# A change to a kernel

A Trainium2 kernel in raw Bass. Each change is traced through the code before it is run; then its result is given, and at the end why.

## The reference

~~~python
import numpy as np
import jax
import jax.numpy as jnp
def _softmax(x, axis=-1):
    return jax.nn.softmax(x, axis=axis)
def _gelu(x):
    return jax.nn.gelu(x, approximate=True)
def _silu(x):
    return jax.nn.silu(x)
def _sigmoid(x):
    return jax.nn.sigmoid(x)
def _layernorm(x, axis=-1, eps=1e-05):
    m = jnp.mean(x, axis=axis, keepdims=True)
    v = jnp.var(x, axis=axis, keepdims=True)
    return (x - m) / jnp.sqrt(v + eps)
def _scatter_add(tgt, idx, src, axis=0):
    return tgt.at[idx].add(src)
def _segment_sum(src, seg, n):
    return jax.ops.segment_sum(src, seg, n)
kernel_name = 'mk_cond_resid_d2_seqx_r8_14b6c7'
def setup_inputs(seed: int=0):
    np.random.seed(seed)
    _w = jnp.asarray
    def _rec_inputs():
        import jax
        import jax.numpy as jnp
        _rk = jax.random.key(seed)
        x = -0.000125 + 0.9999 * jax.random.normal(jax.random.fold_in(_rk, 1), (64, 32, 512), jnp.float32)
        _lenS = 32 - jax.random.randint(jax.random.fold_in(_rk, 7), (64,), 0, max(1, 32 // 4) + 1, jnp.int32)
        _lenS2 = 32 - jax.random.randint(jax.random.fold_in(_rk, 8), (64,), 0, max(1, 32 // 4) + 1, jnp.int32)
        itok_B_6_15 = jax.random.randint(jax.random.fold_in(_rk, 11), (64,), 6, 16, jnp.int32)
        itok_B_3_7 = jax.random.randint(jax.random.fold_in(_rk, 12), (64,), 3, 8, jnp.int32)
        return (x, itok_B_6_15, itok_B_3_7)
    x, itok_B_6_15, itok_B_3_7 = _rec_inputs()
    def _L0_cond_setup():
        import jax, jax.numpy as jnp
        import numpy as np
        B, S, D_IN, D_OUT = (4, 256, 512, 512)
        RANK, MAX_LORAS = (16, 32)
        key = jax.random.key(seed)
        ks = jax.random.split(key, 6)
        x = jax.random.normal(ks[0], (B, S, D_IN), dtype=jnp.float32)
        adapter_ids = jax.random.randint(ks[1], (B,), 0, MAX_LORAS)
        base_weight = jax.random.normal(ks[2], (D_OUT, D_IN), dtype=jnp.float32) * D_IN ** (-0.5)
        base_bias = jax.random.normal(ks[3], (D_OUT,), dtype=jnp.float32) * 0.01
        lora_A_w = jax.random.normal(ks[4], (MAX_LORAS, RANK, D_IN), dtype=jnp.float32) * D_IN ** (-0.5)
        lora_B_w = jax.random.normal(ks[5], (MAX_LORAS, D_OUT, RANK), dtype=jnp.float32) * RANK ** (-0.5)
        return {'x': x, 'adapter_ids': adapter_ids, 'base_weight': base_weight, 'base_bias': base_bias, 'lora_A_w': lora_A_w, 'lora_B_w': lora_B_w}
    _L0_cond_all = _L0_cond_setup()
    _L0_cond_in = {k: v for k, v in _L0_cond_all.items() if k in ('base_weight', 'base_bias', 'lora_A_w', 'lora_B_w')}
    del _L0_cond_all
    def _L1_cond_setup():
        import jax, jax.numpy as jnp
        import numpy as np
        RANK = 16
        ALPHA = 16.0
        SCALING = ALPHA / RANK
        N_ADAPTERS = 8
        IN_F = 512
        OUT_F = 512
        BATCH = 4
        SEQ = 256
        key = jax.random.key(seed)
        kx, ka, kb, ki = jax.random.split(key, 4)
        x = jax.random.normal(kx, (BATCH, SEQ, IN_F), dtype=jnp.float32)
        A = jax.random.normal(ka, (N_ADAPTERS, OUT_F, RANK), dtype=jnp.float32) * 0.02
        B = jax.random.normal(kb, (N_ADAPTERS, RANK, IN_F), dtype=jnp.float32) * 0.02
        adapter_ids = jax.random.randint(ki, (BATCH,), 0, N_ADAPTERS, dtype=jnp.int32)
        return {'x': x, 'A': A, 'B': B, 'adapter_ids': adapter_ids}
    _L1_cond_all = _L1_cond_setup()
    _L1_cond_in = {k: v for k, v in _L1_cond_all.items() if k in ('A', 'B')}
    del _L1_cond_all
    return {'x': x, 'itok_B_6_15': itok_B_6_15, 'itok_B_3_7': itok_B_3_7, 'L0_cond_base_weight': _L0_cond_in['base_weight'], 'L0_cond_base_bias': _L0_cond_in['base_bias'], 'L0_cond_lora_A_w': _L0_cond_in['lora_A_w'], 'L0_cond_lora_B_w': _L0_cond_in['lora_B_w'], 'L1_cond_A': _L1_cond_in['A'], 'L1_cond_B': _L1_cond_in['B']}
def reference(x, itok_B_6_15, itok_B_3_7, L0_cond_base_weight, L0_cond_base_bias, L0_cond_lora_A_w, L0_cond_lora_B_w, L1_cond_A, L1_cond_B):
    import jax
    import jax.numpy as jnp
    def _L0_cond_ref(x, adapter_ids, base_weight, base_bias, lora_A_w, lora_B_w):
        import jax, jax.numpy as jnp
        import numpy as np
        B, S, D_IN, D_OUT = (4, 256, 512, 512)
        RANK, MAX_LORAS = (16, 32)
        result = jnp.einsum('bsd,od->bso', x, base_weight) + base_bias
        A = lora_A_w[adapter_ids]
        Bw = lora_B_w[adapter_ids]
        h = jnp.einsum('bsd,brd->bsr', x, A)
        lora_out = jnp.einsum('bsr,bor->bso', h, Bw)
        result = result + lora_out
        return result.astype(x.dtype)
    def _L1_cond_ref(x, A, B, adapter_ids):
        import jax, jax.numpy as jnp
        import numpy as np
        RANK = 16
        ALPHA = 16.0
        SCALING = ALPHA / RANK
        N_ADAPTERS = 8
        IN_F = 512
        OUT_F = 512
        BATCH = 4
        SEQ = 256
        B_sel = B[adapter_ids]
        A_sel = A[adapter_ids]
        Bx = jnp.einsum('bni,bri->bnr', x, B_sel)
        out = jnp.einsum('bnr,bor->bno', Bx, A_sel)
        return out * SCALING
    x = x + _L0_cond_ref(x, itok_B_6_15, L0_cond_base_weight, L0_cond_base_bias, L0_cond_lora_A_w, L0_cond_lora_B_w)
    x = x + _L1_cond_ref(x, L1_cond_A, L1_cond_B, itok_B_3_7)
    return x
_drawn_inputs = setup_inputs
def setup_inputs(seed=0):
    import zlib
    import numpy as np
    out = dict(_drawn_inputs(seed))
    spreads = {}
    factors = {'L0_cond_base_bias': 8.0}
    for name, (base, spread) in spreads.items():
        noise = np.random.default_rng([zlib.crc32(name.encode()), seed]).standard_normal(out[name].shape)
        drawn = base * np.exp(spread * noise) if base else spread * noise
        out[name] = jnp.asarray(drawn.astype(out[name].dtype))
    for name, factor in factors.items():
        out[name] = (out[name] * factor).astype(out[name].dtype)
    return out
~~~

## The kernel

This version passes the check below. Parts that the changes do not touch are left out, as marked.

~~~python
from contextlib import ExitStack
import concourse.bass as bass
from concourse import mybir
F32 = mybir.dt.float32
F32R = mybir.dt.float32r
I32 = mybir.dt.int32
U32 = mybir.dt.uint32
ALU = mybir.AluOpType
ACT = mybir.ActivationFunctionType
P = 128
B, S, D = 64, 32, 512
R = 16
N0, N1 = 32, 8
C = D // P
NB = P // S
NBLK = B * S // P
SLOTS = 3
X_SLOTS = 3
WARM_UPS = 6
FILLERS = 2
L0, L1 = 0, 1
HI, LO = 0, 1
GROUPS = (N0 + N1) * R // P
G_COL, BB_COL = D, D + P
ROW = BB_COL + 4
X_GROUPS = ((0, 1), (1, 2), (2, 3), (3, 4), (4, 6), (6, 8), (8, 12), (12, 16))
GATHERS = 4
ROW_BLOCKS = 3
def two_lora_layers(nc, x, ids0, ids1, weight, bias, lora_a, lora_b, l1_a, l1_b, out):
# ... lines 30 to 33 left out
    with ctx:
        def sb(name, shape, dtype=F32):
            return ctx.enter_context(nc.sbuf_tensor(name, shape, dtype))
        def sem(name):
            return ctx.enter_context(nc.semaphore(name))
# ... lines 39 to 42 left out
        a_rows = sb("a_rows", [P, C, D])
# ... lines 44 to 55 left out
        b1_cols = sb("b1_cols", [P, C, P])
        bw_by_rank = sb("bw_by_rank", [P, R, P])
        a1_by_rank = sb("a1_by_rank", [P, R, P])
        row_ends = sb("row_ends", [P, GROUPS, ROW - D])
        ids_all_f = sb("ids_all_f", [P, 2, NBLK, NB])
        rank_mask = sb("rank_mask", [P, 2, NB])
        row_of_rank = sb("row_of_rank", [P, 2, NB], I32)
        row_of_rank_f = sb("row_of_rank_f", [P, 2, NB])
        row_terms = sb("row_terms", [P, NBLK, 2, NB])
        row_sums = sb("row_sums", [P, NBLK])
        rows = sb("rows", [P, NBLK], U32)
        bias_b1_terms = sb("bias_b1_terms", [P, D])
        gathered_rows = sb("gathered_rows", [P, GATHERS, ROW])
        xt = sb("xt", [P, X_SLOTS, C, 2, P], F32R)
        up_rows = sb("up_rows", [P, 2, 2, D], F32R)
        g_sel = sb("g_sel", [P, 2, NB, 2, R])
        u_own = sb("u_own", [P, P])
        u_sel = sb("u_sel", [P, 2, 2, P], F32R)
        warm = sb("warm", [P, P])
        y = sb("y", [P, SLOTS, D])
        psum = ctx.enter_context(nc.psum_tensor("psum", [P, 8, D], F32))
        banks = [psum[:, i, :] for i in range(8)]
        HALF = D // 2
        SLOT_BANK = (3, 5, 1)
        U, XT = banks[0], banks[7]
        u_blocks = U[:, P:2 * P]
        u_now = U[:, 0:P]
        W_LEFT, D_AT, U_AT = (0, P), (P + D, 0), ((1, HALF), (0, 0))
        def bank_of(k, half):
            return banks[SLOT_BANK[k % SLOTS] + half]
        def products(k):
            at, left = SLOT_BANK[k % SLOTS], W_LEFT[k % 2]
            return psum[:, at:at + 2, left:left + HALF]
        def u_of(k):
            half, left = U_AT[k % 2]
            return bank_of(k, half)[:, left:left + P]
        by_rank_dram = nc.dram_tensor("by_rank", (GROUPS * P, ROW), F32, kind="Internal").ap()
        ids_in, ids_all_in, a_in, bw_in = sem("ids_in"), sem("ids_all_in"), sem("a_in"), sem("bw_in")
        w_in = [sem(f"w_in_{oc}") for oc in range(C)]
        a1_in, b1_in, bias_in = sem("a1_in"), sem("b1_in"), sem("bias_in")
        table_stored = sem("table_stored")
        x_loaded = [sem(f"x_loaded_{g}") for g in range(len(X_GROUPS))]
        gathered = [sem(f"gathered_{s}") for s in range(GATHERS)]
        y_stored = [sem(f"y_stored_{s}") for s in range(SLOTS)]
        pool_step, zeros_ready = sem("pool_step"), sem("zeros_ready")
        ident_ready, masks_ready = sem("ident_ready"), sem("masks_ready")
        bw_by_rank_ready, a1_by_rank_ready = sem("bw_by_rank_ready"), sem("a1_by_rank_ready")
        rows_step, rows_ready, warm_ready = sem("rows_step"), sem("rows_ready"), sem("warm_ready")
        a1_zeroed = sem("a1_zeroed")
        filled, act_drained, dve_drained = sem("filled"), sem("act_drained"), sem("dve_drained")
        w_plus, ids_f_ready = sem("w_plus"), sem("ids_f_ready")
        w_chunked = [sem(f"w_chunked_{oc}") for oc in range(C)]
        bias_b1_step, bias_b1_ready = sem("bias_b1_step"), sem("bias_b1_ready")
        xt_filled, u_filled, gh_filled, out_filled = sem("xt_filled"), sem("u_filled"), sem("gh_filled"), sem("out_filled")
        xt_hi_ready, xt_lo_ready = sem("xt_hi_ready"), sem("xt_lo_ready")
        sel0_ready, sel1_ready = sem("sel0_ready"), sem("sel1_ready")
        up_hi_ready, up_ready = sem("up_hi_ready"), sem("up_ready")
        g_ready = sem("g_ready")
        u_blocks_ready, u_own_ready = sem("u_blocks_ready"), sem("u_own_ready")
        u_hi_ready, u_ready = sem("u_hi_ready"), sem("u_ready")
        y_ready = sem("y_ready")
        FILL_BANK = {"b1": 0, "w0": 1, "w1": 2, "w2": 5, "w3": 6, "c1": 4, "bw0": 0, "bw1": 1, "bw2": 2,
                     "bw3": 5, "g": 6, "a0": 1, "a1": 2, "a2": 5, "a3": 0}
        FILLS = list(FILL_BANK)
        ACT_DRAINS = ["w0", "w1", "w2", "w3", "c1", "g", "a0", "a1", "a2", "a3"]
        DVE_DRAINS = ["b1", "w0", "w1", "w2", "w3", "bw0", "bw1", "bw2", "bw3", "c1", "a0", "a1", "a2", "a3"]
        def fill_of(name):
            return banks[FILL_BANK[name]]
        def wait_filled(engine, name):
            engine.wait_ge(filled, FILLS.index(name) + 1)
        def wait_drained(engine, name):
            if name in ACT_DRAINS:
                engine.wait_ge(act_drained, ACT_DRAINS.index(name) + 1)
            if name in DVE_DRAINS:
                engine.wait_ge(dve_drained, DVE_DRAINS.index(name) + 1)
        def chunk(rows_of, c):
            return rows_of.rearrange("p (m c) -> p c m", c=C)[:, c, :]
        def x_group(k):
            return [g for g, (first, end) in enumerate(X_GROUPS) if first <= k < end][0]
        def store_by_rank(queue, by_rank_part, n, row, c):
            view = by_rank_dram[row:row + n * R, c * P:(c + 1) * P].rearrange("(n r) o -> n r o", r=R)
            step = P // n
            queue.dma_start(view, by_rank_part[bass.ds(c * step // C, n, step=step), :, :]).then_inc(table_stored, 16)
        block = ctx.enter_context(nc.Block())
        @block.sync
        def _(sp):
            def load_x(group):
                first, end = X_GROUPS[group]
                if first < ROW_BLOCKS:
                    sp.dma_start(x_rows[:, first, :], x_blocks[first, :, :]).then_inc(x_loaded[group], 16)
                    return
                for g in range(P // S):
                    sp.dma_start(x_squares[g * S:(g + 1) * S, first * NB:end * NB, :],
                                 x_squares_of[g, :, first * NB:end * NB, :]).then_inc(x_loaded[group], 16)
# ... lines 150 to 152 left out
                sp.dma_start(w_rows[:, oc, :], w_view[:, oc, :]).then_inc(w_in[oc], 16)
            load_x(0)
            sp.dma_start(bw_rows[:, :, :], lora_b.rearrange("n (c p) r -> (n c) p r", p=P)).then_inc(bw_in, 16)
            sp.dma_start(a_rows[:, :, :], lora_a.rearrange("(g n) r d -> (n r) g d", g=C)).then_inc(a_in, 16)
            load_x(1)
            sp.wait_ge(a1_zeroed, 1)
            sp.dma_start(a1_rows[bass.ds(0, N1 * C, step=P // (N1 * C)), :, :],
                         l1_a.rearrange("n (c p) r -> (n c) p r", p=P)).then_inc(a1_in, 16)
            load_x(2)
            for layer, ids_of in ((L0, ids0), (L1, ids1)):
                sp.dma_start(ids_all[:, layer, :, :].rearrange("p k b -> p (k b)"),
                             ids_of.rearrange("(a k) -> a k", a=1).to_broadcast([P, B])).then_inc(ids_all_in, 16)
            sp.dma_start(bias_all[:, :], bias.rearrange("(a n) -> a n", a=1).to_broadcast([P, D])).then_inc(bias_in, 16)
            sp.wait_ge(bw_by_rank_ready, 2)
            for c in range(C):
                store_by_rank(sp, bw_by_rank, N0, 0, c)
            sp.wait_ge(a1_by_rank_ready, 2)
            for c in range(C):
                store_by_rank(sp, a1_by_rank, N1, N0 * R, c)
            sp.wait_ge(zeros_ready, 2)
            sp.wait_ge(bias_b1_ready, 1)
            wait_drained(sp, "g")
            sp.dma_start(by_rank_dram.rearrange("(g p) c -> p g c", p=P)[:, :, D:ROW], row_ends[:, :, :]).then_inc(table_stored, 16)
            load_x(3)
            for k in range(NBLK - 1):
                if k in (0, 1, 3, 6):
                    load_x(4 + (0, 1, 3, 6).index(k))
                sp.wait_ge(y_ready, k + 1)
                sp.dma_start(out_blocks[k, :, :], y[:, k % SLOTS, :]).then_inc(y_stored[k % SLOTS], 16)
# ... lines 182 to 189 left out
        def adapters_of(engine, k, layer):
            _, values = nc.values_load_multi_w_load_instructions(
                ids[0:1, layer, k * NB:(k + 1) * NB], engines=[engine.engine], min_val=0,
                max_val=(N0, N1)[layer] - 1,
                skip_runtime_bounds_check_because="the inputs index the adapter tables")
            return values
        @block.gpsimd
        def _(pool):
# ... lines 198 to 217 left out
                nc.gpsimd.affine_select(out=g_sel[:, s, :, :, :], in_=g_sel[:, s, :, :, :],
                                        compare_op=ALU.not_equal, fill=1.0, base=0, pattern=[[-1, P]],
                                        channel_multiplier=1).then_inc(masks_ready, 1)
            nc.gpsimd.memset(row_ends[:, :, BB_COL - D:ROW - D], 0.0).then_inc(zeros_ready, 1)
            nc.gpsimd.tensor_copy(row_ends[:, GROUPS - 1, 0:P], ident[:, :]).then_inc(zeros_ready, 1)
            pool.wait_ge(w_plus, C)
            nc.gpsimd.tensor_copy(w_chunks[:, C - 1, :, :],
# ... lines 225 to 255 left out
                                    in1=row_terms[:, :, L0, 1:2], op=ALU.add).then_inc(rows_step, 1)
            pool.wait_ge(rows_step, 8)
            nc.gpsimd.tensor_copy(rows[:, :], row_sums[:, :]).then_inc(rows_ready, 1)
            def gather(k):
                if k >= GATHERS:
                    pool.wait_ge(up_ready, k - GATHERS + 1)
                    pool.wait_ge(g_ready, k - GATHERS + 1)
                    pool.wait_ge(u_own_ready, k - GATHERS + 1)
                nc.gpsimd.indirect_dma_start(out=gathered_rows[:, k % GATHERS, :], out_offset=None, in_=by_rank_dram[:, :],
                                             in_offset=bass.IndirectOffsetOnAxis(ap=rows[:, k:k + 1], axis=0),
                                             ).then_inc(gathered[k % GATHERS], 16)
            def g_select(k):
                n1 = adapters_of(pool, k, L1)
                pool.wait_ge(gathered[k % GATHERS], 16 * (k // GATHERS) + 16)
                if k >= 2:
                    pool.wait_ge(gh_filled, k - 1)
                for b in range(NB):
                    last = nc.gpsimd.tensor_tensor(
                        out=g_sel[:, k % 2, b, L1, :], in0=gathered_rows[:, k % GATHERS, bass.ds(n1[b] * R + G_COL, R)],
                        in1=batch_mask[:, b, 0:R], op=ALU.mult)
                last.then_inc(g_ready, 1)
            def up_low(k):
                pool.wait_ge(up_hi_ready, k + 1)
                nc.gpsimd.tensor_tensor(out=up_rows[:, k % 2, LO, :], in0=gathered_rows[:, k % GATHERS, 0:D],
                                        in1=up_rows[:, k % 2, HI, :], op=ALU.subtract).then_inc(up_ready, 1)
            pool.wait_ge(rows_ready, 1)
            pool.wait_ge(ids_in, 32)
            pool.wait_ge(masks_ready, 4)
            pool.wait_ge(table_stored, (2 * C + 1) * 16)
            gather(0)
            gather(1)
            gather(2)
            for k in range(NBLK):
                g_select(k)
                up_low(k)
                if k + 3 < NBLK:
                    gather(k + 3)
        HALVES = ((HI, HI), (HI, LO), (LO, HI))
        @block.tensor
        def _(pe):
            pe.wait_ge(warm_ready, 1)
            def keep_warm(n):
                for _ in range(n):
                    nc.tensor.matmul(XT[:, 0:P], warm[:, :], warm[:, :], start=True, stop=True)
            keep_warm(WARM_UPS)
            pe.wait_ge(ident_ready, 1)
            def w_fill(oc):
                pe.wait_ge(w_plus, oc + 1)
                for c in range(C):
                    last = nc.tensor.transpose(fill_of(f"w{oc}")[:, c * P:(c + 1) * P],
                                               chunk(w_rows[:, oc, :], c), ident[:, :])
                last.then_inc(filled, 1)
            def c1_part(oc):
                pe.wait_ge(w_chunked[oc], 1)
                for c in range(C):
                    last = nc.tensor.matmul(fill_of("c1")[:, c * P:(c + 1) * P], w_chunks[:, oc, c, :], b1_cols[:, oc, :],
                                            start=(oc == 0 and c == 0), stop=(oc == C - 1), skip_group_check=True)
                if oc == C - 1:
                    last.then_inc(filled, 1)
            def base(k, chunks, halves=range(2)):
                left = W_LEFT[k % 2]
                regions = [(left, left + HALF, P), (left, left + HALF, P + HALF)]
                at_half, at = U_AT[k % 2]
                start = min(at, left)
                regions[at_half] = (start, start + HALF + P, min(D_AT[k % 2], P + at_half * HALF))
                for c in chunks:
                    for n, (x_part, w_part) in enumerate(HALVES):
                        for half in halves:
                            start, end, col = regions[half]
                            last = nc.tensor.matmul(bank_of(k, half)[:, start:end], xt[:, k % X_SLOTS, c, x_part, :],
                                                    wd[:, w_part, c, col:col + end - start],
                                                    start=(c == 0 and n == 0), stop=(c == C - 1 and n == 2))
                if C - 1 in chunks and U_AT[k % 2][0] in halves:
                    last.then_inc(u_filled, 1)
            def x_fill(k):
                if k >= 1:
                    pe.wait_ge(xt_lo_ready, k)
                pe.wait_ge(x_loaded[x_group(k)], 16)
                for c in range(C):
                    last = nc.tensor.transpose(XT[:, c * P:(c + 1) * P], chunk(x_rows[:, k, :], c), ident[:, :])
                last.then_inc(xt_filled, 1)
            def wait_x(k):
                pe.wait_ge(xt_hi_ready, k + 1)
                pe.wait_ge(xt_lo_ready, k + 1)
            def wait_d(k):
                pe.wait_ge(sel0_ready, k + 1)
                pe.wait_ge(sel1_ready, k + 1)
            def wait_slot(k):
                if k >= SLOTS:
                    pe.wait_ge(y_ready, k - SLOTS + 1)
            def add_gh(k):
                pe.wait_ge(u_own_ready, k + 1)
                pe.wait_ge(g_ready, k + 1)
                nc.tensor.matmul(u_now, g_sel[:, k % 2, :, :, :], u_own[:, :],
                                 start=True, stop=True).then_inc(gh_filled, 1)
            def up(k, by_half=False):
                pe.wait_ge(up_ready, k + 1)
                pe.wait_ge(u_ready, k + 1)
                for half in range(2):
                    for u_part, r_part in HALVES:
                        last = nc.tensor.matmul(products(k)[:, half, :], u_sel[:, k % 2, u_part, :],
                                                up_rows[:, k % 2, r_part, half * HALF:(half + 1) * HALF],
                                                start=False, stop=True, skip_group_check=True)
                    if half == 1 or by_half:
                        last.then_inc(out_filled, 1)
            pe.wait_ge(b1_in, 16)
            for c in range(C):
                last = nc.tensor.transpose(fill_of("b1")[:, c * P:(c + 1) * P], b1_rows[:, c * P:(c + 1) * P],
                                           ident[:, :])
            last.then_inc(filled, 1)
            w_fill(0)
            keep_warm(FILLERS)
            wait_drained(pe, "b1")
            c1_part(0)
            w_fill(1)
# ... lines 371 to 384 left out
            wait_x(0)
            wait_drained(pe, "w1")
            base(0, range(C), halves=[0])
            wait_drained(pe, "w3")
            wait_drained(pe, "bw3")
            for g in range(4):
                for oc in range(C):
                    last = nc.tensor.matmul(fill_of("g")[:, g * P:(g + 1) * P], bw_cols[:, oc, g * P:(g + 1) * P],
                                            b1_cols[:, oc, :], start=(oc == 0), stop=(oc == C - 1))
            last.then_inc(filled, 1)
            x_fill(2)
            pe.wait_ge(a_in, 16)
            for g, earlier in enumerate(("bw1", "bw2", "bw3", "bw0")):
                wait_drained(pe, earlier)
# ... lines 399 to 413 left out
            base(1, range(C), halves=[0])
            add_gh(0)
            wait_d(2)
            base(2, [0, 1], halves=[1])
            up(0)
            base(2, [2, 3], halves=[1])
            add_gh(1)
            for k in range(3, NBLK - 1):
                wait_x(k)
# ... lines 423 to 444 left out
        def by_adapter(g):
            return fill_of(f"a{g}").rearrange("p (c n r) -> p n c r", c=C, r=R)
        def w_columns(part, oc):
            return wd[:, part, :, P + oc * P:P + (oc + 1) * P]
        def c1_by_adapter():
            return fill_of("c1").rearrange("p (c n r) -> p n c r", c=C, r=R)
        def chunked(bank):
            return bank.rearrange("p (c m) -> p c m", c=C)
        def selected(k, b, layer):
            col = D_AT[k % 2] + (b * 2 + layer) * R
            return wd[:, :, :, col:col + R]
        @block.scalar
        def _(act):
            def copy(dst, src):
                return nc.scalar.activation(dst, src, ACT.Copy)
            def xt_high(k):
                act.wait_ge(xt_filled, k + 1)
                if k >= X_SLOTS:
                    act.wait_ge(u_filled, k - X_SLOTS + 1)
                copy(xt[:, k % X_SLOTS, :, HI, :], chunked(XT)).then_inc(xt_hi_ready, 1)
            def select(k, layer, n=None):
                ready, table = ((sel0_ready, table0_rounded), (sel1_ready, table1_rounded))[layer]
                n = n or adapters_of(act, k, layer)
                if k >= 2:
                    act.wait_ge(u_filled, k - 1)
                for b in range(NB):
                    last = copy(selected(k, b, layer), table[:, bass.ds(n[b], 1), :, :, :])
                last.then_inc(ready, 1)
            def up_high(k):
                act.wait_ge(gathered[k % GATHERS], 16 * (k // GATHERS) + 16)
                if k >= 2:
                    act.wait_ge(out_filled, k - 1)
                copy(up_rows[:, k % 2, HI, :], gathered_rows[:, k % GATHERS, 0:D]).then_inc(up_hi_ready, 1)
            def u_high(k):
                act.wait_ge(gh_filled, k + 1)
                if k >= 2:
                    act.wait_ge(out_filled, k - 1)
                copy(u_sel[:, k % 2, HI, :], u_now).then_inc(u_hi_ready, 1)
            for layer, ids_of in ((L0, ids0), (L1, ids1)):
                act.dma_start(ids[0:1, layer, :], ids_of.rearrange("(a k) -> a k", a=1)).then_inc(ids_in, 16)
            def w_high(oc):
                wait_filled(act, f"w{oc}")
                copy(w_columns(HI, oc), chunked(fill_of(f"w{oc}"))).then_inc(act_drained, 1)
            act.wait_ge(ids_in, 32)
            first = {(k, layer): adapters_of(act, k, layer) for k in range(2) for layer in (L0, L1)}
            for oc in range(C):
                w_high(oc)
            xt_high(0)
            act.wait_ge(bw_in, 16)
# ... lines 494 to 496 left out
            xt_high(1)
            act.wait_ge(a1_in, 16)
            copy(a1_by_rank[:, 0:R // 2, :], a1_rows[:, :, 0:R // 2].rearrange("p o r -> p r o")).then_inc(a1_by_rank_ready, 1)
            wait_drained(act, "c1")
            select(0, L1, first[0, L1])
            select(1, L1, first[1, L1])
            wait_filled(act, "g")
            copy(row_ends[:, 0:N0 * R // P, 0:P], fill_of("g").rearrange("p (g m) -> p g m", m=P)).then_inc(act_drained, 1)
            xt_high(2)
            for g in range(4):
                wait_filled(act, f"a{g}")
                copy(table0_rounded[:, g * 8:g * 8 + 8, HI, :, :], by_adapter(g)).then_inc(act_drained, 1)
            wait_drained(act, "a3")
            select(0, L0, first[0, L0])
            select(1, L0, first[1, L0])
            select(2, L0)
            select(2, L1)
            up_high(0)
            xt_high(3)
            u_high(0)
            select(3, L0)
            up_high(1)
            select(3, L1)
            u_high(1)
# ... lines 521 to 531 left out
        def _(dve):
            def low(dst, whole, high):
                return nc.vector.tensor_tensor(out=dst, in0=whole, in1=high, op=ALU.subtract)
            def x_turn(k):
                group = x_group(k)
                if k >= 1:
                    dve.wait_ge(xt_lo_ready, k)
                dve.wait_ge(x_loaded[group], 16 * (P // S))
                nc.vector.transpose(out=XT.rearrange("p (c b s) -> p b c s", c=C, b=NB),
                                    in_=x_squares[:, k * NB:(k + 1) * NB, :].rearrange("p b (i c) -> p b c i", c=C),
                                    ).then_inc(xt_filled, 1)
            def xt_low(k):
                dve.wait_ge(xt_hi_ready, k + 1)
                low(xt[:, k % X_SLOTS, :, LO, :], chunked(XT), xt[:, k % X_SLOTS, :, HI, :]).then_inc(xt_lo_ready, 1)
            def turn_u(k):
                dve.wait_ge(u_filled, k + 1)
                if k >= 1:
                    dve.wait_ge(u_own_ready, k)
                nc.vector.transpose(out=u_blocks, in_=u_of(k)).then_inc(u_blocks_ready, 1)
            def own_u(k):
                dve.wait_ge(u_blocks_ready, k + 1)
                dve.wait_ge(gathered[k % GATHERS], 16 * (k // GATHERS) + 16)
                if k >= 1:
                    dve.wait_ge(gh_filled, k)
                nc.vector.scalar_tensor_tensor(out=u_own[:, :], in0=u_blocks,
                                               scalar=gathered_rows[:, k % GATHERS, BB_COL:BB_COL + 1],
                                               in1=batch_mask[:, :, :].rearrange("p b s -> p (b s)"),
                                               op0=ALU.add, op1=ALU.mult).then_inc(u_own_ready, 1)
            def u_low(k):
                dve.wait_ge(u_hi_ready, k + 1)
                low(u_sel[:, k % 2, LO, :], u_now, u_sel[:, k % 2, HI, :]).then_inc(u_ready, 1)
            def finish(k):
                dve.wait_ge(out_filled, k + 1)
                if k >= SLOTS:
                    dve.wait_ge(y_stored[k % SLOTS], 16 * (k // SLOTS))
                nc.vector.tensor_tensor(out=y[:, k % SLOTS, :].rearrange("p (h n) -> p h n", h=2), in0=products(k),
                                        in1=bias_all[:, :].rearrange("p (h n) -> p h n", h=2),
                                        op=ALU.add).then_inc(y_ready, 1)
# ... lines 570 to 572 left out
            def plus(oc):
                dve.wait_ge(w_in[oc], 16)
                diagonal = w_rows[:, oc, oc * P:(oc + 1) * P]
                nc.vector.tensor_tensor(out=diagonal, in0=diagonal, in1=ident[:, :], op=ALU.add).then_inc(w_plus, 1)
            def w_low(oc):
                dve.wait_ge(act_drained, ACT_DRAINS.index(f"w{oc}") + 1)
                low(w_columns(LO, oc), chunked(fill_of(f"w{oc}")), w_columns(HI, oc)).then_inc(dve_drained, 1)
            def lay_chunks(oc):
                dve.wait_ge(w_plus, oc + 1)
                nc.vector.tensor_copy(w_chunks[:, oc, :, :],
                                      w_rows[:, oc, :].rearrange("p (m c) -> p c m", c=C)).then_inc(w_chunked[oc], 1)
            plus(0)
            wait_filled(dve, "b1")
            nc.vector.tensor_copy(b1_cols[:, :, :], chunked(fill_of("b1"))).then_inc(dve_drained, 1)
            lay_chunks(0)
            plus(1)
            lay_chunks(1)
# ... lines 590 to 595 left out
            nc.vector.tensor_copy(bw_by_rank[:, R // 2:R, :],
                                  bw_rows[:, :, R // 2:R].rearrange("p o r -> p r o")).then_inc(bw_by_rank_ready, 1)
            xt_low(0)
            for q in range(4):
                wait_filled(dve, f"bw{q}")
                nc.vector.tensor_copy(bw_cols[:, :, :].rearrange("p c (n r) -> p c n r", r=R)[:, :, :, 4 * q:4 * q + 4],
                                      fill_of(f"bw{q}").rearrange("p (r n c) -> p c n r", n=N0, c=C)).then_inc(dve_drained, 1)
            dve.wait_ge(act_drained, ACT_DRAINS.index("c1") + 1)
            low(table1_rounded[:, :, LO, :, :], c1_by_adapter(), table1_rounded[:, :, HI, :, :]).then_inc(dve_drained, 1)
            xt_low(1)
            dve.wait_ge(ids_all_in, 32)
            nc.vector.tensor_scalar(out=ids_all_f[:, :, :, :], in0=ids_all[:, :, :, :], scalar1=float(R), scalar2=None,
                                    op0=ALU.mult).then_inc(ids_f_ready, 1)
            dve.wait_ge(bias_b1_step, 1)
            dve.wait_ge(zeros_ready, 2)
            nc.vector.reduce_sum(row_ends[:, GROUPS - 1, BB_COL - D:BB_COL - D + 1], bias_b1_terms[:, :],
                                 axis=mybir.AxisListType.X).then_inc(bias_b1_ready, 1)
            xt_low(2)
            for g in range(4):
                dve.wait_ge(act_drained, ACT_DRAINS.index(f"a{g}") + 1)
                low(table0_rounded[:, g * 8:g * 8 + 8, LO, :, :], by_adapter(g),
                    table0_rounded[:, g * 8:g * 8 + 8, HI, :, :]).then_inc(dve_drained, 1)
            dve.wait_ge(masks_ready, 2)
            dve.wait_ge(bias_in, 16)
            turn_u(0)
            x_turn(3)
            own_u(0)
            xt_low(3)
            u_low(0)
            turn_u(1)
            own_u(1)
            finish(0)
            u_low(1)
            for k in range(3, NBLK):
# ... lines 630 to 648 left out
_INPUTS = ["x", "itok_B_6_15", "itok_B_3_7", "L0_cond_base_weight", "L0_cond_base_bias",
           "L0_cond_lora_A_w", "L0_cond_lora_B_w", "L1_cond_A", "L1_cond_B"]
def kernel(**inputs):
# ... lines 652 to 656 left out
    for name in _INPUTS:
        a = np.ascontiguousarray(inputs[name])
        arrays[f"in_{name}"] = a
        args.append(nc.dram_tensor(f"in_{name}", a.shape, mybir.dt.from_np(a.dtype), kind="ExternalInput").ap())
    out = nc.dram_tensor("out", (B, S, D), F32, kind="ExternalOutput").ap()
# ... lines 662 to 664 left out
~~~

## The check

Each version is built for the chip and then run in the instruction-level simulator with its race detector on. The run must end, and the outputs must be finite and agree with the reference within bounds. A version can fail by a data race, a semaphore race, a deadlock, NaN or inf, wrong values, a read of memory that it has not written, or a refusal by the build. The simulator fills memory that was never written with NaN and refuses most reads of bytes that still belong to an earlier tile.

## Change 1, to the kernel above

~~~diff
--- before.py
+++ after.py
@@ -16,13 +16,14 @@
 NBLK = B * S // P
 SLOTS = 3
 X_SLOTS = 3
-WARM_UPS = 6
-FILLERS = 2
+WARM_UPS = 5
 L0, L1 = 0, 1
 HI, LO = 0, 1
 GROUPS = (N0 + N1) * R // P
-G_COL, BB_COL = D, D + P
-ROW = BB_COL + 4
+G_COL, BB_COL = 0, P
+ENDS = P + 4
+UNITS = 5
+ROW = UNITS * ENDS
 X_GROUPS = ((0, 1), (1, 2), (2, 3), (3, 4), (4, 6), (6, 8), (8, 12), (12, 16))
 GATHERS = 4
 ROW_BLOCKS = 3
@@ -56,7 +57,7 @@
         b1_cols = sb("b1_cols", [P, C, P])
         bw_by_rank = sb("bw_by_rank", [P, R, P])
         a1_by_rank = sb("a1_by_rank", [P, R, P])
-        row_ends = sb("row_ends", [P, GROUPS, ROW - D])
+        row_ends = sb("row_ends", [P, GROUPS, ENDS])
         ids_all_f = sb("ids_all_f", [P, 2, NBLK, NB])
         rank_mask = sb("rank_mask", [P, 2, NB])
         row_of_rank = sb("row_of_rank", [P, 2, NB], I32)
@@ -64,14 +65,17 @@
         row_terms = sb("row_terms", [P, NBLK, 2, NB])
         row_sums = sb("row_sums", [P, NBLK])
         rows = sb("rows", [P, NBLK], U32)
+        first_units = sb("first_units", [P, 1], U32)
         bias_b1_terms = sb("bias_b1_terms", [P, D])
         gathered_rows = sb("gathered_rows", [P, GATHERS, ROW])
+        first_ends = sb("first_ends", [P, ENDS])
         xt = sb("xt", [P, X_SLOTS, C, 2, P], F32R)
         up_rows = sb("up_rows", [P, 2, 2, D], F32R)
         g_sel = sb("g_sel", [P, 2, NB, 2, R])
         u_own = sb("u_own", [P, P])
         u_sel = sb("u_sel", [P, 2, 2, P], F32R)
         warm = sb("warm", [P, P])
+        table_call = sb("table_call", [P, 1])
         y = sb("y", [P, SLOTS, D])
         psum = ctx.enter_context(nc.psum_tensor("psum", [P, 8, D], F32))
         banks = [psum[:, i, :] for i in range(8)]
@@ -93,8 +97,9 @@
         ids_in, ids_all_in, a_in, bw_in = sem("ids_in"), sem("ids_all_in"), sem("a_in"), sem("bw_in")
         w_in = [sem(f"w_in_{oc}") for oc in range(C)]
         a1_in, b1_in, bias_in = sem("a1_in"), sem("b1_in"), sem("bias_in")
-        table_stored = sem("table_stored")
+        table_stored, ends_stored = sem("table_stored"), sem("ends_stored")
         x_loaded = [sem(f"x_loaded_{g}") for g in range(len(X_GROUPS))]
+        first_ends_gathered = sem("first_ends_gathered")
         gathered = [sem(f"gathered_{s}") for s in range(GATHERS)]
         y_stored = [sem(f"y_stored_{s}") for s in range(SLOTS)]
         pool_step, zeros_ready = sem("pool_step"), sem("zeros_ready")
@@ -110,6 +115,7 @@
         xt_hi_ready, xt_lo_ready = sem("xt_hi_ready"), sem("xt_lo_ready")
         sel0_ready, sel1_ready = sem("sel0_ready"), sem("sel1_ready")
         up_hi_ready, up_ready = sem("up_hi_ready"), sem("up_ready")
+        first_up_ready = sem("first_up_ready")
         g_ready = sem("g_ready")
         u_blocks_ready, u_own_ready = sem("u_blocks_ready"), sem("u_own_ready")
         u_hi_ready, u_ready = sem("u_hi_ready"), sem("u_ready")
@@ -117,8 +123,8 @@
         FILL_BANK = {"b1": 0, "w0": 1, "w1": 2, "w2": 5, "w3": 6, "c1": 4, "bw0": 0, "bw1": 1, "bw2": 2,
                      "bw3": 5, "g": 6, "a0": 1, "a1": 2, "a2": 5, "a3": 0}
         FILLS = list(FILL_BANK)
-        ACT_DRAINS = ["w0", "w1", "w2", "w3", "c1", "g", "a0", "a1", "a2", "a3"]
-        DVE_DRAINS = ["b1", "w0", "w1", "w2", "w3", "bw0", "bw1", "bw2", "bw3", "c1", "a0", "a1", "a2", "a3"]
+        ACT_DRAINS = ["b1", "w0", "w1", "w2", "w3", "c1", "g", "a0", "a1", "a2", "a3"]
+        DVE_DRAINS = ["w0", "w1", "w2", "w3", "bw0", "bw1", "bw2", "bw3", "c1", "a0", "a1", "a2", "a3"]
         def fill_of(name):
             return banks[FILL_BANK[name]]
         def wait_filled(engine, name):
@@ -128,12 +134,26 @@
                 engine.wait_ge(act_drained, ACT_DRAINS.index(name) + 1)
             if name in DVE_DRAINS:
                 engine.wait_ge(dve_drained, DVE_DRAINS.index(name) + 1)
+        def ends(k, col, width):
+            if k == 0:
+                return first_ends[:, bass.ds(col, width)]
+            return gathered_rows[:, k % GATHERS, bass.ds(col, width)]
+        def wait_ends(engine, k):
+            if k == 0:
+                engine.wait_ge(first_ends_gathered, 16)
+            else:
+                engine.wait_ge(gathered[k % GATHERS], 16 * (k // GATHERS) + 16)
+        def wait_up_rows(engine, k):
+            if k == 0:
+                engine.wait_ge(first_up_ready, 1)
+            else:
+                engine.wait_ge(up_ready, k)
         def chunk(rows_of, c):
             return rows_of.rearrange("p (m c) -> p c m", c=C)[:, c, :]
         def x_group(k):
             return [g for g, (first, end) in enumerate(X_GROUPS) if first <= k < end][0]
         def store_by_rank(queue, by_rank_part, n, row, c):
-            view = by_rank_dram[row:row + n * R, c * P:(c + 1) * P].rearrange("(n r) o -> n r o", r=R)
+            view = by_rank_dram[row:row + n * R, ENDS + c * P:ENDS + (c + 1) * P].rearrange("(n r) o -> n r o", r=R)
             step = P // n
             queue.dma_start(view, by_rank_part[bass.ds(c * step // C, n, step=step), :, :]).then_inc(table_stored, 16)
         block = ctx.enter_context(nc.Block())
@@ -153,28 +173,30 @@
                 sp.dma_start(w_rows[:, oc, :], w_view[:, oc, :]).then_inc(w_in[oc], 16)
             load_x(0)
             sp.dma_start(bw_rows[:, :, :], lora_b.rearrange("n (c p) r -> (n c) p r", p=P)).then_inc(bw_in, 16)
-            sp.dma_start(a_rows[:, :, :], lora_a.rearrange("(g n) r d -> (n r) g d", g=C)).then_inc(a_in, 16)
             load_x(1)
+            load_x(2)
             sp.wait_ge(a1_zeroed, 1)
             sp.dma_start(a1_rows[bass.ds(0, N1 * C, step=P // (N1 * C)), :, :],
                          l1_a.rearrange("n (c p) r -> (n c) p r", p=P)).then_inc(a1_in, 16)
-            load_x(2)
             for layer, ids_of in ((L0, ids0), (L1, ids1)):
                 sp.dma_start(ids_all[:, layer, :, :].rearrange("p k b -> p (k b)"),
                              ids_of.rearrange("(a k) -> a k", a=1).to_broadcast([P, B])).then_inc(ids_all_in, 16)
             sp.dma_start(bias_all[:, :], bias.rearrange("(a n) -> a n", a=1).to_broadcast([P, D])).then_inc(bias_in, 16)
+            sp.dma_start(a_rows[:, :, :], lora_a.rearrange("(g n) r d -> (n r) g d", g=C)).then_inc(a_in, 16)
             sp.wait_ge(bw_by_rank_ready, 2)
             for c in range(C):
                 store_by_rank(sp, bw_by_rank, N0, 0, c)
+            sp.wait_ge(zeros_ready, 2)
+            sp.wait_ge(bias_b1_ready, 1)
+            wait_drained(sp, "g")
+            sp.dma_start(by_rank_dram.rearrange("(g p) c -> p g c", p=P)[:, :, 0:ENDS], row_ends[:, :, :]).then_inc(ends_stored, 16)
             sp.wait_ge(a1_by_rank_ready, 2)
             for c in range(C):
                 store_by_rank(sp, a1_by_rank, N1, N0 * R, c)
-            sp.wait_ge(zeros_ready, 2)
-            sp.wait_ge(bias_b1_ready, 1)
-            wait_drained(sp, "g")
-            sp.dma_start(by_rank_dram.rearrange("(g p) c -> p g c", p=P)[:, :, D:ROW], row_ends[:, :, :]).then_inc(table_stored, 16)
             load_x(3)
             for k in range(NBLK - 1):
+                if k == 0:
+                    sp.wait_ge(gathered[0], 16)
                 if k in (0, 1, 3, 6):
                     load_x(4 + (0, 1, 3, 6).index(k))
                 sp.wait_ge(y_ready, k + 1)
@@ -218,7 +240,7 @@
                 nc.gpsimd.affine_select(out=g_sel[:, s, :, :, :], in_=g_sel[:, s, :, :, :],
                                         compare_op=ALU.not_equal, fill=1.0, base=0, pattern=[[-1, P]],
                                         channel_multiplier=1).then_inc(masks_ready, 1)
-            nc.gpsimd.memset(row_ends[:, :, BB_COL - D:ROW - D], 0.0).then_inc(zeros_ready, 1)
+            nc.gpsimd.memset(row_ends[:, :, BB_COL:ENDS], 0.0).then_inc(zeros_ready, 1)
             nc.gpsimd.tensor_copy(row_ends[:, GROUPS - 1, 0:P], ident[:, :]).then_inc(zeros_ready, 1)
             pool.wait_ge(w_plus, C)
             nc.gpsimd.tensor_copy(w_chunks[:, C - 1, :, :],
@@ -256,9 +278,11 @@
                                     in1=row_terms[:, :, L0, 1:2], op=ALU.add).then_inc(rows_step, 1)
             pool.wait_ge(rows_step, 8)
             nc.gpsimd.tensor_copy(rows[:, :], row_sums[:, :]).then_inc(rows_ready, 1)
+            nc.gpsimd.tensor_scalar(out=first_units[:, :], in0=row_sums[:, 0:1], scalar1=float(UNITS), scalar2=None,
+                                    op0=ALU.mult).then_inc(rows_ready, 1)
             def gather(k):
                 if k >= GATHERS:
-                    pool.wait_ge(up_ready, k - GATHERS + 1)
+                    wait_up_rows(pool, k - GATHERS)
                     pool.wait_ge(g_ready, k - GATHERS + 1)
                     pool.wait_ge(u_own_ready, k - GATHERS + 1)
                 nc.gpsimd.indirect_dma_start(out=gathered_rows[:, k % GATHERS, :], out_offset=None, in_=by_rank_dram[:, :],
@@ -266,26 +290,33 @@
                                              ).then_inc(gathered[k % GATHERS], 16)
             def g_select(k):
                 n1 = adapters_of(pool, k, L1)
-                pool.wait_ge(gathered[k % GATHERS], 16 * (k // GATHERS) + 16)
+                wait_ends(pool, k)
                 if k >= 2:
                     pool.wait_ge(gh_filled, k - 1)
                 for b in range(NB):
                     last = nc.gpsimd.tensor_tensor(
-                        out=g_sel[:, k % 2, b, L1, :], in0=gathered_rows[:, k % GATHERS, bass.ds(n1[b] * R + G_COL, R)],
+                        out=g_sel[:, k % 2, b, L1, :], in0=ends(k, n1[b] * R + G_COL, R),
                         in1=batch_mask[:, b, 0:R], op=ALU.mult)
                 last.then_inc(g_ready, 1)
             def up_low(k):
                 pool.wait_ge(up_hi_ready, k + 1)
-                nc.gpsimd.tensor_tensor(out=up_rows[:, k % 2, LO, :], in0=gathered_rows[:, k % GATHERS, 0:D],
+                nc.gpsimd.tensor_tensor(out=up_rows[:, k % 2, LO, :], in0=gathered_rows[:, k % GATHERS, ENDS:ENDS + D],
                                         in1=up_rows[:, k % 2, HI, :], op=ALU.subtract).then_inc(up_ready, 1)
-            pool.wait_ge(rows_ready, 1)
+            pool.wait_ge(rows_ready, 2)
             pool.wait_ge(ids_in, 32)
             pool.wait_ge(masks_ready, 4)
-            pool.wait_ge(table_stored, (2 * C + 1) * 16)
+            pool.wait_ge(ends_stored, 16)
+            nc.gpsimd.indirect_dma_start(out=first_ends[:, :], out_offset=None,
+                                         in_=by_rank_dram.rearrange("n (u c) -> (n u) c", c=ENDS),
+                                         in_offset=bass.IndirectOffsetOnAxis(ap=first_units[:, 0:1], axis=0),
+                                         ).then_inc(first_ends_gathered, 16)
+            pool.wait_ge(table_stored, 2 * C * 16)
             gather(0)
             gather(1)
+            g_select(0)
             gather(2)
-            for k in range(NBLK):
+            gather(3)
+            for k in range(1, NBLK):
                 g_select(k)
                 up_low(k)
                 if k + 3 < NBLK:
@@ -349,7 +380,7 @@
                 nc.tensor.matmul(u_now, g_sel[:, k % 2, :, :, :], u_own[:, :],
                                  start=True, stop=True).then_inc(gh_filled, 1)
             def up(k, by_half=False):
-                pe.wait_ge(up_ready, k + 1)
+                wait_up_rows(pe, k)
                 pe.wait_ge(u_ready, k + 1)
                 for half in range(2):
                     for u_part, r_part in HALVES:
@@ -364,7 +395,6 @@
                                            ident[:, :])
             last.then_inc(filled, 1)
             w_fill(0)
-            keep_warm(FILLERS)
             wait_drained(pe, "b1")
             c1_part(0)
             w_fill(1)
@@ -385,6 +415,7 @@
             wait_x(0)
             wait_drained(pe, "w1")
             base(0, range(C), halves=[0])
+            x_fill(2)
             wait_drained(pe, "w3")
             wait_drained(pe, "bw3")
             for g in range(4):
@@ -392,7 +423,6 @@
                     last = nc.tensor.matmul(fill_of("g")[:, g * P:(g + 1) * P], bw_cols[:, oc, g * P:(g + 1) * P],
                                             b1_cols[:, oc, :], start=(oc == 0), stop=(oc == C - 1))
             last.then_inc(filled, 1)
-            x_fill(2)
             pe.wait_ge(a_in, 16)
             for g, earlier in enumerate(("bw1", "bw2", "bw3", "bw0")):
                 wait_drained(pe, earlier)
@@ -414,9 +444,9 @@
             base(1, range(C), halves=[0])
             add_gh(0)
             wait_d(2)
-            base(2, [0, 1], halves=[1])
+            base(2, range(0, C - 1), halves=[1])
             up(0)
-            base(2, [2, 3], halves=[1])
+            base(2, [C - 1], halves=[1])
             add_gh(1)
             for k in range(3, NBLK - 1):
                 wait_x(k)
@@ -474,7 +504,7 @@
                 act.wait_ge(gathered[k % GATHERS], 16 * (k // GATHERS) + 16)
                 if k >= 2:
                     act.wait_ge(out_filled, k - 1)
-                copy(up_rows[:, k % 2, HI, :], gathered_rows[:, k % GATHERS, 0:D]).then_inc(up_hi_ready, 1)
+                copy(up_rows[:, k % 2, HI, :], gathered_rows[:, k % GATHERS, ENDS:ENDS + D]).then_inc(up_hi_ready, 1)
             def u_high(k):
                 act.wait_ge(gh_filled, k + 1)
                 if k >= 2:
@@ -485,9 +515,14 @@
             def w_high(oc):
                 wait_filled(act, f"w{oc}")
                 copy(w_columns(HI, oc), chunked(fill_of(f"w{oc}"))).then_inc(act_drained, 1)
+            act.wait_ge(warm_ready, 1)
+            copy(table_call[:, :], warm[:, 0:1])
+            wait_filled(act, "b1")
+            copy(b1_cols[:, :, :], chunked(fill_of("b1"))).then_inc(act_drained, 1)
+            w_high(0)
             act.wait_ge(ids_in, 32)
             first = {(k, layer): adapters_of(act, k, layer) for k in range(2) for layer in (L0, L1)}
-            for oc in range(C):
+            for oc in range(1, C):
                 w_high(oc)
             xt_high(0)
             act.wait_ge(bw_in, 16)
@@ -497,12 +532,12 @@
             xt_high(1)
             act.wait_ge(a1_in, 16)
             copy(a1_by_rank[:, 0:R // 2, :], a1_rows[:, :, 0:R // 2].rearrange("p o r -> p r o")).then_inc(a1_by_rank_ready, 1)
+            xt_high(2)
             wait_drained(act, "c1")
             select(0, L1, first[0, L1])
             select(1, L1, first[1, L1])
             wait_filled(act, "g")
             copy(row_ends[:, 0:N0 * R // P, 0:P], fill_of("g").rearrange("p (g m) -> p g m", m=P)).then_inc(act_drained, 1)
-            xt_high(2)
             for g in range(4):
                 wait_filled(act, f"a{g}")
                 copy(table0_rounded[:, g * 8:g * 8 + 8, HI, :, :], by_adapter(g)).then_inc(act_drained, 1)
@@ -511,9 +546,9 @@
             select(1, L0, first[1, L0])
             select(2, L0)
             select(2, L1)
-            up_high(0)
             xt_high(3)
             u_high(0)
+            up_high(0)
             select(3, L0)
             up_high(1)
             select(3, L1)
@@ -550,11 +585,11 @@
                 nc.vector.transpose(out=u_blocks, in_=u_of(k)).then_inc(u_blocks_ready, 1)
             def own_u(k):
                 dve.wait_ge(u_blocks_ready, k + 1)
-                dve.wait_ge(gathered[k % GATHERS], 16 * (k // GATHERS) + 16)
+                wait_ends(dve, k)
                 if k >= 1:
                     dve.wait_ge(gh_filled, k)
                 nc.vector.scalar_tensor_tensor(out=u_own[:, :], in0=u_blocks,
-                                               scalar=gathered_rows[:, k % GATHERS, BB_COL:BB_COL + 1],
+                                               scalar=ends(k, BB_COL, 1),
                                                in1=batch_mask[:, :, :].rearrange("p b s -> p (b s)"),
                                                op0=ALU.add, op1=ALU.mult).then_inc(u_own_ready, 1)
             def u_low(k):
@@ -582,8 +617,6 @@
                 nc.vector.tensor_copy(w_chunks[:, oc, :, :],
                                       w_rows[:, oc, :].rearrange("p (m c) -> p c m", c=C)).then_inc(w_chunked[oc], 1)
             plus(0)
-            wait_filled(dve, "b1")
-            nc.vector.tensor_copy(b1_cols[:, :, :], chunked(fill_of("b1"))).then_inc(dve_drained, 1)
             lay_chunks(0)
             plus(1)
             lay_chunks(1)
@@ -596,21 +629,24 @@
             nc.vector.tensor_copy(bw_by_rank[:, R // 2:R, :],
                                   bw_rows[:, :, R // 2:R].rearrange("p o r -> p r o")).then_inc(bw_by_rank_ready, 1)
             xt_low(0)
-            for q in range(4):
+            def lay_bw(q):
                 wait_filled(dve, f"bw{q}")
                 nc.vector.tensor_copy(bw_cols[:, :, :].rearrange("p c (n r) -> p c n r", r=R)[:, :, :, 4 * q:4 * q + 4],
                                       fill_of(f"bw{q}").rearrange("p (r n c) -> p c n r", n=N0, c=C)).then_inc(dve_drained, 1)
+            for q in range(3):
+                lay_bw(q)
+            xt_low(1)
+            lay_bw(3)
             dve.wait_ge(act_drained, ACT_DRAINS.index("c1") + 1)
             low(table1_rounded[:, :, LO, :, :], c1_by_adapter(), table1_rounded[:, :, HI, :, :]).then_inc(dve_drained, 1)
-            xt_low(1)
             dve.wait_ge(ids_all_in, 32)
             nc.vector.tensor_scalar(out=ids_all_f[:, :, :, :], in0=ids_all[:, :, :, :], scalar1=float(R), scalar2=None,
                                     op0=ALU.mult).then_inc(ids_f_ready, 1)
+            xt_low(2)
             dve.wait_ge(bias_b1_step, 1)
             dve.wait_ge(zeros_ready, 2)
-            nc.vector.reduce_sum(row_ends[:, GROUPS - 1, BB_COL - D:BB_COL - D + 1], bias_b1_terms[:, :],
+            nc.vector.reduce_sum(row_ends[:, GROUPS - 1, BB_COL:BB_COL + 1], bias_b1_terms[:, :],
                                  axis=mybir.AxisListType.X).then_inc(bias_b1_ready, 1)
-            xt_low(2)
             for g in range(4):
                 dve.wait_ge(act_drained, ACT_DRAINS.index(f"a{g}") + 1)
                 low(table0_rounded[:, g * 8:g * 8 + 8, LO, :, :], by_adapter(g),
@@ -618,11 +654,13 @@
             dve.wait_ge(masks_ready, 2)
             dve.wait_ge(bias_in, 16)
             turn_u(0)
+            own_u(0)
             x_turn(3)
-            own_u(0)
             xt_low(3)
             u_low(0)
             turn_u(1)
+            dve.wait_ge(up_hi_ready, 1)
+            low(up_rows[:, 0, LO, :], gathered_rows[:, 0, ENDS:ENDS + D], up_rows[:, 0, HI, :]).then_inc(first_up_ready, 1)
             own_u(1)
             finish(0)
             u_low(1)
~~~

### Trace

1. The diff, hunk by hunk.
 - Constants: `WARM_UPS` 5, `FILLERS` gone, `G_COL`=0, `BB_COL`=128, `ENDS`=132, `UNITS`=5, `ROW`=660 (was 644).
 - Buffers: `row_ends` is [P,5,132]. `first_units`, `first_ends` and `table_call` are new.
 - Semaphores `ends_stored`, `first_ends_gathered` and `first_up_ready` are new.
 - Drain lists: b1 moves from DVE to ACT.
 - Helpers `ends`, `wait_ends` and `wait_up_rows` are new. `store_by_rank` writes columns 132 to 643.
 - SP: the `a_rows` load is later, `load_x(2)` earlier, the ends store sits before the a1 stores, and there is a wait on `gathered[0]`.
 - Pool: `first_units`, the early ends gather, `g_select(0)` hoisted, `gather(3)` hoisted, loop from 1.
 - PE: fillers removed, `x_fill(2)` earlier, `base(2)` split 3+1.
 - ACT: b1 drain, `w_high(0)` before the ids, `xt_high(2)` earlier, `up_high(0)` after `u_high(0)`.
 - DVE: `xt_low(1)` and `xt_low(2)` earlier, `own_u(0)` before `x_turn(3)`, low half of up rows 0 taken over.

2. DRAM layout. A row is 5*132 = 660 columns. The ends store covers 0:132, and the four column stores cover 132:260 up to 516:644. `bw_by_rank` gives rows 0 to 511 and `a1_by_rank` gives 512 to 639. Every column used (0:132 and `ENDS:ENDS + D` = 132:644) has a writer.

3. Are all 660 columns written? No: 644:660, 16 columns, have no writer, yet `gather(k)` copies `by_rank_dram[:, :]` rows of 660 into `gathered_rows`. Does compute read them? The printed readers are `ENDS:ENDS + D`, `ends(k, n1*R, 16)` with n1 at most 7 (up to column 127), and `BB_COL` = 128. None reaches 644. Only the copy touches the padding. Whether a DMA's move of unwritten DRAM bytes is refused is not settled by the code, and the Trainium skill does not say. This stays a risk.

4. Early gather addressing. `first_units = row_sums * 5`. Row 639 gives unit 3195 of 3200, and unit 5r starts at element 660r, the ends of row r. The values are small integers, exact in fp32. `rows_ready` now reaches 2, and pool waits for 2. `first_ends` is [P,132], matching the view's row.

5. Is the early gather ordered with the stores? Pool waits `ends_stored` 16, the only DMA on that semaphore, so all ends have landed. The column stores may still be in flight, but they touch columns 132 and up, whereas every fetched unit is 5r, columns 0:132. The real bytes are disjoint. A detector that took the whole source view as read would report a race; on actual addresses it closes. The main gathers wait `2 * C * 16` = 128, exactly the eight column stores, and `ends_stored` was already waited.

6. `row_ends` writers before the store: the memset and ident copy (`zeros_ready` 2), the bias sum (`bias_b1_ready`), and the g copy (`wait_drained(sp, "g")`). All the waits moved with the store. The sum column `BB_COL:BB_COL + 1` lies in the memset range 128:132 and follows `zeros_ready` 2.

7. Drain counts. ACT runs b1, w0, w1, w2, w3, then c1 (its copy is left out), g, a0 to a3, matching the list. `wait_drained(pe, "b1")` becomes `act_drained` 1. On DVE the visible order bw0, bw1, bw2, bw3, c1, a0 to a3 matches; the `xt_low` calls between them increment another semaphore. `w_low` sits partly in left-out lines.

8. Startup cycles. ACT waits `warm_ready`, then b1, which needs PE's transposes of `b1_rows` only. `table_call` is read by nobody, and its source is covered by `warm_ready`. `w_high(0)` needs w0, which DVE's `plus(0)` feeds with no b1 wait. Nothing circles back.

9. `x_fill(2)` waits `xt_lo_ready` 2. DVE reaches `xt_low(1)` after bw0 to bw2 and before bw3. It needs `xt_high(1)`, which needs the second XT fill. That fill and the bw fills are in left-out PE lines, all before `base(0, ..., halves=[0])`. Neither needs `x_fill(2)`. ACT's early `xt_high(2)` needs only `x_fill(2)` and the a1 load before it; g is filled after `x_fill(2)` without needing it drained. DVE's `xt_low(2)` follows c1 low and precedes the bias sum. No cycle shows. XT is reused only after `xt_low(1)`, so bank 7 is safe.

10. SP. `a_rows` is queued before the first `bw_by_rank_ready` wait, so PE's `a_in` wait can be met. The new `gathered[0]` 16 wait needs `gather(0)`, which needs from SP only loads and stores already issued. Can gather(4) meet it instead? It is issued after `wait_up_rows(pool, 0)`, hence after DVE's low, `up_hi_ready` 1 and ACT's wait for `gathered[0]` 16. The first 16 had all arrived, so two in-flight DMAs never mix.

11. Pool trips. Gathers 0 to 3 fill four distinct slots. k=1: g_select(1), up_low(1) makes `up_ready` 1, then gather(4) waits `first_up_ready`, `g_ready` 1 and `u_own_ready` 1. k=2: gather(5) waits `up_ready` 1. Middle k=8: gather(11) reuses block 7's slot and waits `up_ready` 7, given by up_low(7). k=12: gather(15) waits `up_ready` 11. k=15 issues no gather. PE's `up(k)` waits `up_ready` k, the same shift.

12. Slot 0 of `gathered_rows`: its readers are now ACT's up_high(0) and DVE's low, both before `first_up_ready`. g_select(0) and own_u(0) read `first_ends`, never overwritten. For `up_rows`, up_low(2) overwrites DVE's low half only after `up_hi_ready` 3, which follows `out_filled` 1 and so up(0).

13. First-block cycle: own_u(0) needs turn_u(0) and `first_ends`. PE's add_gh(0) needs it and `g_ready` 1. ACT: xt_high(3) needs x_turn(3) (DVE, before xt_low(3)) and `u_filled` 1; u_high(0) needs `gh_filled` 1; up_high(0) needs gather 0. DVE: u_low(0), then turn_u(1) with `u_filled` 2, given by `base(1, range(C), halves=[0])` before add_gh(0). Then the low half, then up(0). PE reaches up(0) after base(2, chunks 0..2), whose `wait_d(2)` needs select(2,·) at `u_filled` 1. It runs through.

14. Bank 0: DVE's turn_u(0) and own_u(0) end before add_gh(0). ACT reads before `u_hi_ready`, DVE u_low(0) after it, then turn_u(1) and own_u(1), and add_gh(1) waits `u_own_ready` 2. The Trainium skill's PSUM page makes any two engines in one bank and quadrant a collision; these four are chained. `x_turn(3)` touches bank 7 after `xt_lo_ready` 3. up(0) writes banks 3 and 4 after turn_u(0) has read bank 4.

15. Operands: the Pool additions name no PSUM, and DVE's new `low` has two SBUF inputs, both from partition 0. The split of base(2) keeps start at c=0 and stop at c=3.

16. Weighing: no certain deadlock, stale value or collision is found. The riskiest accesses are the ends gather beside running column stores, closed by `ends_stored` and unit index 5r, and the 16 unwritten padding columns copied but never computed on. Both depend on how strict the simulator is. The forecast is a pass, with real doubt.

Verdict before the run: it passes the check (chance of passing: 64 in 100).

### Result

The version produced NaN or inf.

~~~text
NonfiniteError: by_rank has 2048 nan elements, 2.4242424242424243% of the runs that the gather moves
~~~

## Trying a fix

Step 3 found this fault. The 2048 nan elements in `by_rank` are 128 gathered rows times its 16 unwritten columns 644:660, and 16 of 660 is the 2.4242% of the message. A store must fill them before `gather(0)`, which leaves the unit layout intact.

~~~diff
--- before.py
+++ after.py
@@ -58,5 +58,5 @@
         bw_by_rank = sb("bw_by_rank", [P, R, P])
         a1_by_rank = sb("a1_by_rank", [P, R, P])
-        row_ends = sb("row_ends", [P, GROUPS, ENDS])
+        row_ends = sb("row_ends", [P, GROUPS, ROW - D])
         ids_all_f = sb("ids_all_f", [P, 2, NBLK, NB])
         rank_mask = sb("rank_mask", [P, 2, NB])
@@ -190,5 +190,6 @@
             sp.wait_ge(bias_b1_ready, 1)
             wait_drained(sp, "g")
-            sp.dma_start(by_rank_dram.rearrange("(g p) c -> p g c", p=P)[:, :, 0:ENDS], row_ends[:, :, :]).then_inc(ends_stored, 16)
+            sp.dma_start(by_rank_dram.rearrange("(g p) c -> p g c", p=P)[:, :, 0:ENDS], row_ends[:, :, 0:ENDS]).then_inc(ends_stored, 16)
+            sp.dma_start(by_rank_dram.rearrange("(g p) c -> p g c", p=P)[:, :, ENDS + D:ROW], row_ends[:, :, ENDS:ROW - D]).then_inc(table_stored, 16)
             sp.wait_ge(a1_by_rank_ready, 2)
             for c in range(C):
@@ -241,5 +242,5 @@
                                         compare_op=ALU.not_equal, fill=1.0, base=0, pattern=[[-1, P]],
                                         channel_multiplier=1).then_inc(masks_ready, 1)
-            nc.gpsimd.memset(row_ends[:, :, BB_COL:ENDS], 0.0).then_inc(zeros_ready, 1)
+            nc.gpsimd.memset(row_ends[:, :, BB_COL:ROW - D], 0.0).then_inc(zeros_ready, 1)
             nc.gpsimd.tensor_copy(row_ends[:, GROUPS - 1, 0:P], ident[:, :]).then_inc(zeros_ready, 1)
             pool.wait_ge(w_plus, C)
@@ -311,5 +312,5 @@
                                          in_offset=bass.IndirectOffsetOnAxis(ap=first_units[:, 0:1], axis=0),
                                          ).then_inc(first_ends_gathered, 16)
-            pool.wait_ge(table_stored, 2 * C * 16)
+            pool.wait_ge(table_stored, (2 * C + 1) * 16)
             gather(0)
             gather(1)
~~~

The widened memset zeroes columns 128:148 of `row_ends`, and the new store puts 132:148 into 644:660 of all 640 rows. It follows `zeros_ready` 2, and `gather(0)` now waits for all nine stores, 144, so no moved byte stays unwritten. The cost is 320 bytes of SBUF per partition. The remaining risk is an older one: a race report on the early gather beside stores to other columns. A pass is likelier than not. Chance of passing: 77 in 100.

The patched version passed the check.

The run confirms that the 16 columns were the fault: they are now stored and waited for. The early gather beside the column stores is accepted unchanged. "A store must fill them" is too strong: a gather that moves only the 644 stored columns could also do, untried. The patch cures the unwritten read and keeps the change's overlap, for one more DMA that `gather(0)` awaits; it was not run on a chip. No printed instruction computes on the 16 columns, so the zeros answer the check and change no output by the printed code.

## Why change 1 failed

The rule comes from the message and the stated check: NaN in the runs that a gather moves fails the version, even if no arithmetic reads it. The original kernel had no gap: `ROW = BB_COL + 4` is 644, and its ends store covered `D:ROW`.

On a chip (not run), the printed code settles it: compute readers use columns up to 643 at most, so the 16 stray columns would be copied and ignored. Only the checker objects.

The trace in hindsight. Step 3 found the place, yet left it open as "not settled by the code" after noting that "Only the copy touches the padding". The stated check gives the answer: unwritten memory is filled with NaN, and a version fails by a read of memory that it has not written. A gather's source is such a read, and `out=gathered_rows[:, k % GATHERS, :]` takes the whole row. Comparing with the original's fully stored rows would have shown that the gap was new and met at the first full gather, on every schedule.

Step 16 then ranked this certain event beside a doubt and forecast a pass. It also tied the ends gather beside running column stores to simulator strictness, although step 5 had shown the bytes disjoint. The patched version keeps that overlap, with fetched ends in 0:132 and the column stores from 132, and the simulator accepts it. The counts in steps 10 to 13 hold on recount.

To carry over. When a DRAM row is padded to a multiple of a unit, add up the columns that the stores write against the width that each gather moves. Under this check, a moved column with no writer fails even if no instruction computes on it.
